# A change to a kernel

A Trainium2 kernel in raw Bass. Each change is traced through the code before it is run; then its result is given, and at the end why.

## The inputs

From the reference program:

~~~python
kernel_name = 'mk_adj_resnorm_d1_adj_r2_20b569'
_drawn_inputs = setup_inputs
def setup_inputs(seed: int=0):
    np.random.seed(seed)
    _w = jnp.asarray
    def _rec_inputs():
        import jax
        import jax.numpy as jnp
        _gk = jax.random.key(seed)
        x = 0.0002141 + 1 * jax.random.normal(jax.random.fold_in(_gk, 1), (8192, 128), jnp.float32)
        _a = jax.random.bernoulli(jax.random.fold_in(_gk, 2), 0.000976562, (8192, 8192))
        _a = jnp.logical_or(_a, jnp.swapaxes(_a, -1, -2))
        _a = jnp.logical_or(_a, jnp.eye(8192, dtype=bool))
        adj = _a.astype(jnp.int32)
        return (x, adj)
    x, adj = _rec_inputs()
    def _L0_gnn_setup():
        import jax, jax.numpy as jnp
        import numpy as np
        N, IN_DIM, OUT_DIM, K = (3072, 128, 32, 4)
        NEG_SLOPE = 0.2
        key = jax.random.key(seed)
        k1, k2, k3, k4 = jax.random.split(key, 4)
        h = jax.random.normal(k1, (N, IN_DIM), dtype=jnp.float32)
        adj = jax.random.randint(k2, (N, N), 0, 2, dtype=jnp.int32)
        W = jax.random.normal(k3, (OUT_DIM * K, IN_DIM), dtype=jnp.float32) * (1.414 / np.sqrt(IN_DIM))
        a = jax.random.normal(k4, (K, 2 * OUT_DIM), dtype=jnp.float32) * (1.414 / np.sqrt(OUT_DIM))
        return {'h': h, 'adj': adj, 'W': W, 'a': a}
    _L0_gnn_all = _L0_gnn_setup()
    _L0_gnn_in = {k: v for k, v in _L0_gnn_all.items() if k in ('W', 'a')}
    del _L0_gnn_all
    return {'x': x, 'adj': adj, 'L0_gnn_W': _L0_gnn_in['W'], 'L0_gnn_a': _L0_gnn_in['a']}
def setup_inputs(seed=0):
    import zlib
    import numpy as np
    out = dict(_drawn_inputs(seed))
    spreads = {}
    factors = {}
    for name, (base, spread) in spreads.items():
        noise = np.random.default_rng([zlib.crc32(name.encode()), seed]).standard_normal(out[name].shape)
        drawn = base * np.exp(spread * noise) if base else spread * noise
        out[name] = jnp.asarray(drawn.astype(out[name].dtype))
    for name, factor in factors.items():
        out[name] = (out[name] * factor).astype(out[name].dtype)
    return out
~~~

## The kernel

This version passes the check below.

~~~python
from contextlib import ExitStack
import concourse.bass as bass
from concourse import mybir
def gat_layernorm(nc, x, adj, W, a, out):
    fp32, bf16, fp16, i32 = mybir.dt.float32, mybir.dt.bfloat16, mybir.dt.float16, mybir.dt.int32
    ALU = mybir.AluOpType
    ACT = mybir.ActivationFunctionType
    AX = mybir.AxisListType
    P = 128
    N, D_IN = x.shape
    HEADS, D_OUT = a.shape[0], a.shape[1] // 2
    D_ALL = HEADS * D_OUT
    SLOPE, EPS = 0.2, 1e-5
    STEEP = 2.0 ** 40
    EXPONENT_BITS = 0x7F800000
    TINY = 1e-37
    IB = 4
    ROWS = IB * P
    GROUPS = N // ROWS
    JB = N // P
    TJ = 4
    OCT = 8
    OCTS = JB // OCT
    XT = N // ROWS
    NB = 4
    NM = 2 * NB
    HC = D_OUT + 1
    BP, FP = 3, 2
    BC, FC = BP * HC, FP * HC
    CH = BC + FC
    CHUNKS = IB * HEADS
    PER_BANK = 512 // CH
    BANKS = -(-CHUNKS // PER_BANK)
    DVE_BANKS = BANKS // 2
    ACT_BANKS = BANKS - DVE_BANKS
    USED = PER_BANK * CH
    ACT_HEADS = 3
    LIGHT = (2, 6)
    PC = D_ALL + 2 * HEADS
    ctx = ExitStack()
    with ctx:
        def sb(name, shape, dt):
            return ctx.enter_context(nc.sbuf_tensor(name, shape, dt))
        def sem(name):
            return ctx.enter_context(nc.semaphore(name))
        G_words = sb("G", [P, JB, HEADS * BC], bf16)
        G = G_words[:, :, :].rearrange("p j (h s c) -> p j h s c", h=HEADS, s=BP)
        F = sb("F", [P, JB, HEADS, FP, HC], fp16)
        M = sb("M", [P, JB, HEADS, FP, HC], fp16)
        s_all = sb("s_all", [P, 2, HEADS, ROWS], fp32)
        adj_t = sb("adj_t", [P, 2, IB, OCT * P], bf16)
        mask = sb("mask", [P, NM, ROWS], bf16)
        step = sb("step", [P, NB, ACT_HEADS, ROWS], bf16)
        T = sb("T", [P, NB, HEADS, ROWS], bf16)
        xr = sb("xr", [P, 2, IB, D_IN], fp32)
        res, y = xr[:, 0], xr[:, 1]
        T_words = T[:, :, :, :].rearrange("p n h r -> p (n h r)").bitcast(fp32)
        w_sb, identf, proj = T_words[:, 0:D_IN], T_words[:, D_IN:D_IN + P], T_words[:, D_IN + P:D_IN + P + PC]
        a_blk = sb("a_blk", [P, 2 * HEADS], fp32)
        identb = sb("identb", [P, P], bf16)
        zeros = sb("zeros", [P, 2], bf16)
        d_act = sb("d_act", [P, OCT, ACT_HEADS], fp32)
        d_dve = sb("d_dve", [P, OCT, 2], fp32)
        s_row = T_words[0:HEADS, 512:512 + 2 * ROWS].rearrange("p (n r) -> p n r", n=2)
        sd = sb("sd", [P, JB, 2 * HEADS], fp32)
        d_steep, d_neg = sd[:, :, 0:HEADS], sd[:, :, HEADS:2 * HEADS]
        Bv, Fv = (s_all[:, 1, h, 0:JB * HEADS].rearrange("p (j h) -> p j h", h=HEADS) for h in range(2))
        alpha = sb("alpha", [P, JB, HEADS], fp32)
        beta = sb("beta", [P, JB, HEADS], fp32)
        d_part = sb("d_part", [P, HEADS], fp32)
        d_max = sb("d_max", [P, HEADS], fp32)
        wh_part = sb("wh_part", [P, 2 * XT], fp32)
        wh_big = sb("wh_big", [P, 2], fp32)
        sigma = sb("sigma", [P, 2], fp32)
        late = sb("late", [P, CHUNKS * CH], fp32)
        wide = late[:, 0:2 * TJ * HEADS * 2 * HC].rearrange("p (n t h k c) -> p n t h k c", n=2, t=TJ, h=HEADS, k=2)
        xT = late[:, 0:2 * ROWS].rearrange("p (n r) -> p n r", n=2)
        acc_sb = late[:, :].rearrange("p (k c) -> p k c", c=CH)
        rden = sb("rden", [P, IB, HEADS], fp32)
        stats = sb("stats", [P, IB, 6], fp32)
        mv = sb("mv", [P, IB, 2], fp32)
        rstd = sb("rstd", [P, IB], fp32)
        eps_t = sb("eps_t", [P, 1], fp32)
        half_t = sb("half_t", [P, IB], fp32)
        Wh = G_words[:, :, :].bitcast(fp32)[:, :, 0:D_ALL]
        bank = [ctx.enter_context(nc.psum_tensor(f"bank{n}", [P, 512], fp32)) for n in range(8)]
        acc, tr, sp = bank[0:BANKS], bank[BANKS:8], bank[BANKS - 2:BANKS]
        trb = [t[:, :].bitcast(bf16) for t in tr]
        sT = nc.dram_tensor("sT_scratch", [HEADS, N], fp32, kind="Internal").ap()
        x_v = x.rearrange("(t b p) f -> t p b f", b=IB, p=P)
        o_v = out.rearrange("(t b p) f -> t p b f", b=IB, p=P)
        adj_v = adj.rearrange("(g b p) (c n) -> g c p b n", b=IB, p=P, n=OCT * P)
        sT_v = sT.rearrange("h (t n) -> t h n", n=ROWS)
        consts_set = sem("consts_set")
        w_loaded = sem("w_loaded")
        x_loaded = [sem(f"x_loaded{n}") for n in range(2)]
        xT_psum = sem("xT_psum")
        xT_copied = sem("xT_copied")
        wT_psum = sem("wT_psum")
        proj_set = sem("proj_set")
        wh_psum = sem("wh_psum")
        wh_copied = sem("wh_copied")
        s_copied = sem("s_copied")
        s_stored = sem("s_stored")
        s_loaded = [sem(f"s_loaded{n}") for n in range(2)]
        d_part_set = sem("d_part_set")
        d_max_set = sem("d_max_set")
        args_set = sem("args_set")
        exps_set = sem("exps_set")
        wide_set = sem("wide_set")
        part_set = sem("part_set")
        f_set = sem("f_set")
        m_set = sem("m_set")
        rest1_set = sem("rest1_set")
        rest2_set = sem("rest2_set")
        adj_loaded = [sem(f"adj_loaded{n}") for n in range(2)]
        transposed = sem("transposed")
        mask_set = sem("mask_set")
        step_pool_set = sem("step_pool_set")
        step_set = sem("step_set")
        d_act_set = sem("d_act_set")
        d_dve_set = sem("d_dve_set")
        T_dve = sem("T_dve")
        T_act = sem("T_act")
        T_pool = sem("T_pool")
        early_done = sem("early_done")
        block_done = sem("block_done")
        acc_done = sem("acc_done")
        acc_dve = sem("acc_dve")
        acc_act = sem("acc_act")
        res_loaded = sem("res_loaded")
        top_set = sem("top_set")
        sums_set = sem("sums_set")
        var_set = sem("var_set")
        rstd_set = sem("rstd_set")
        y_set = sem("y_set")
        stored = sem("stored")
        dve_chain = sem("dve_chain")
        def chunks_of(b):
            return min(PER_BANK, CHUNKS - b * PER_BANK)
        def counts(eng, q, n):
            return [q + k + 1 if isinstance(q, int) else eng.snap(q + k + 1) for k in range(n)]
        block = ctx.enter_context(nc.Block())
        LEAD = NB
        def done(n):
            return n + LEAD
        @block.sync
        def _(sync):
            sync.sem_inc(stored, 16 * LEAD)
            sync.sem_inc(s_stored, 16 * LEAD)
            sync.dma_start(w_sb, W[:, :]).then_inc(w_loaded, 16)
            sync.wait_ge(consts_set, 1)
            for h in range(HEADS):
                for side in range(2):
                    sync.dma_start(a_blk[h * D_OUT:(h + 1) * D_OUT, side * HEADS + h:side * HEADS + h + 1],
                                   a[h:h + 1, side * D_OUT:(side + 1) * D_OUT].rearrange("o n -> n o")
                                   ).then_inc(w_loaded, 16)
            def x_tile(t, n, waits):
                if waits:
                    sync.wait_ge(xT_psum, t - 1)
                sync.dma_start(xr[:, n], x_v[t]).then_inc(x_loaded[n], 16)
            def s_store(t, n):
                sync.wait_ge(s_copied, done(t + 1))
                sync.dma_start(sT_v[t], s_row[:, n]).then_inc(s_stored, 16)
            x_tile(0, 0, False)
            x_tile(1, 1, False)
            with sync.Fori(0, XT // 2 - 1) as u:
                t = 2 * u
                for n in range(2):
                    x_tile(t + n + 2, n, True)
                    s_store(t + n, n)
            for n in range(2):
                s_store(XT - 2 + n, n)
            sync.wait_ge(s_stored, 16 * done(XT))
            def load_s(g, n):
                src = sT_v[g].unsqueeze(0).to_broadcast([P, HEADS, ROWS])
                sync.dma_start(s_all[:, n], src).then_inc(s_loaded[n], 16)
            load_s(0, 0)
            def group(g, n, first=False, last=False):
                if not first:
                    sync.wait_ge(y_set, done(g))
                    sync.dma_start(o_v[g - 1], y).then_inc(stored, 16)
                else:
                    sync.wait_ge(part_set, done(3 * (JB // TJ)))
                if not last:
                    load_s(g + 1, 1 - n)
                sync.dma_start(res, x_v[g]).then_inc(res_loaded, 16)
            group(0, 0, first=True)
            with sync.Fori(0, GROUPS // 2 - 1) as u:
                g = 2 * u + 1
                group(g, 1)
                group(g + 1, 0)
            group(GROUPS - 1, 1, last=True)
            sync.wait_ge(y_set, done(GROUPS))
            sync.dma_start(o_v[GROUPS - 1], y).then_inc(stored, 16)
            sync.wait_ge(stored, 16 * done(GROUPS))
        @block.gpsimd
        def _(pool):
            pool.sem_inc(T_pool, LEAD)
            for n in range(2):
                nc.gpsimd.dma_start(adj_t[:, n], adj_v[0, n]).then_inc(adj_loaded[n], 16)
            nc.gpsimd.memset(a_blk[:, :], 0.0)
            nc.gpsimd.memset(zeros[:, :], 0.0)
            nc.gpsimd.memset(eps_t[:, :], EPS)
            nc.gpsimd.memset(half_t[:, :], -0.5)
            nc.gpsimd.memset(identb[:, :], 0.0)
            nc.gpsimd.memset(identf, 0.0).then_inc(consts_set, 1)
            pool.wait_ge(consts_set, 1)
            nc.gpsimd.affine_select(out=identb[:, :], in_=identb[:, :], compare_op=ALU.not_equal, fill=1.0,
                                    base=0, pattern=[[-1, P]], channel_multiplier=1).then_inc(consts_set, 1)
            nc.gpsimd.affine_select(out=identf, in_=identf, compare_op=ALU.not_equal, fill=1.0,
                                    base=0, pattern=[[-1, P]], channel_multiplier=1).then_inc(consts_set, 1)
            pool.wait_ge(d_part_set, 1)
            nc.gpsimd.partition_all_reduce(d_max[:, :], d_part[:, :], P, bass.bass_isa.ReduceOp.max).then_inc(d_max_set, 1)
            pool.wait_ge(d_part_set, 2)
            nc.gpsimd.partition_all_reduce(wh_big[:, 1:2], wh_big[:, 0:1], P, bass.bass_isa.ReduceOp.max).then_inc(d_max_set, 1)
            with pool.Fori(0, JB // TJ // 2) as u:
                m = 2 * u
                for n in range(2):
                    pool.wait_ge(part_set, done(3 * m + n + 3))
                    nc.gpsimd.tensor_tensor(wide[:, n, :, :, 0], wide[:, n, :, :, 0], G[:, bass.ds((m + n) * TJ, TJ), :, 1, :],
                                            ALU.subtract).then_inc(rest2_set, 1)
            def load_tile(g, c, t, n):
                pool.wait_ge(transposed, (t - 1) * OCT)
                nc.gpsimd.dma_start(adj_t[:, n], adj_v[g, c]).then_inc(adj_loaded[n], 16)
            def inverse_deviation(g):
                pool.wait_ge(var_set, g + 1)
                nc.gpsimd.tensor_tensor(rstd[:, :], mv[:, :, 1], half_t[:, :], ALU.pow).then_inc(rstd_set, 1)
            def add_parts(g):
                top, low = acc_sb[:, :, 0:HC], acc_sb[:, :, BC:BC + HC]
                pool.wait_ge(acc_act, done((g + 1) * ACT_BANKS))
                pool.wait_ge(acc_dve, done((g + 1) * DVE_BANKS))
                nc.gpsimd.tensor_tensor(top, top, acc_sb[:, :, HC:2 * HC], ALU.add).then_inc(top_set, 1)
                nc.gpsimd.tensor_tensor(low, low, acc_sb[:, :, BC + HC:CH], ALU.add)
                pool.wait_ge(top_set, g + 1)
                nc.gpsimd.tensor_tensor(top, top, acc_sb[:, :, 2 * HC:BC], ALU.add).then_inc(sums_set, 1)
            def octet(g, o, half, load=True, next_group=False, sums_of=None, rstd_of=None):
                if load:
                    g_next, o_next = (g + 1, 0) if next_group else (g, o + 1)
                    load_tile(g_next, o_next, g * OCTS + o + 1, 1 - half)
                nth = counts(pool, g * JB + o * OCT, OCT)
                for k in range(OCT):
                    pool.wait_ge(mask_set, nth[k])
                    pool.wait_ge(block_done if k in LIGHT else early_done, nth[k])
                    pool.wait_ge(step_pool_set, nth[k])
                    for h in range(2 if k in LIGHT else 1):
                        last = nc.gpsimd.tensor_tensor(T[:, k % NB, h], step[:, k % NB, h], mask[:, k % NM], ALU.mult)
                    last.then_inc(T_pool, 1)
                    if k == 3 and sums_of is not None:
                        add_parts(sums_of)
                    if k == 3 and rstd_of is not None:
                        inverse_deviation(rstd_of)
            def group(g, first=False, last=False):
                octet(g, 0, 0, load=not first, sums_of=None if first else g - 1)
                octet(g, 1, 1, rstd_of=None if first else g - 1)
                with pool.Fori(1, OCTS // 2 - 1) as u:
                    for half in range(2):
                        octet(g, 2 * u + half, half)
                octet(g, OCTS - 2, 0)
                octet(g, OCTS - 1, 1, load=not last, next_group=True)
            group(0, first=True)
            with pool.Fori(1, GROUPS - 1) as g:
                group(g)
            group(GROUPS - 1, last=True)
            add_parts(GROUPS - 1)
            inverse_deviation(GROUPS - 1)
        @block.scalar
        def _(act):
            for ready in (step_set, part_set, xT_copied, s_copied, acc_act):
                act.sem_inc(ready, LEAD)
            act.wait_ge(wT_psum, 1)
            nc.scalar.copy(proj, sp[0][:, 0:PC]).then_inc(proj_set, 1)
            with act.Fori(0, XT // 2) as u:
                t = 2 * u
                for n in range(2):
                    act.wait_ge(xT_psum, t + n + 1)
                    if n == 0:
                        act.wait_ge(wh_psum, done(t))
                    nc.scalar.copy(xT[:, n], tr[n][:, :]).then_inc(xT_copied, 1)
                for n in range(2):
                    act.wait_ge(wh_psum, done(t + n + 1))
                    act.wait_ge(s_stored, 16 * done(t))
                    nc.scalar.copy(s_row[:, n], sp[n][0:HEADS, :]).then_inc(s_copied, 1)
            act.wait_ge(args_set, 1)
            nc.scalar.activation(Bv[:, :, :], Bv[:, :, :], ACT.Exp)
            nc.scalar.activation(Fv[:, :, :], Fv[:, :, :], ACT.Exp, scale=SLOPE)
            nc.scalar.activation(alpha[:, :, :], alpha[:, :, :], ACT.Exp)
            nc.scalar.activation(beta[:, :, :], beta[:, :, :], ACT.Exp).then_inc(exps_set, 1)
            with act.Fori(0, JB // TJ // 2) as u:
                m = 2 * u
                for part, ready in ((0, wide_set), (1, rest1_set), (2, rest2_set)):
                    for n in range(2):
                        act.wait_ge(ready, m + n + 1)
                        blk = bass.ds((m + n) * TJ, TJ)
                        last = nc.scalar.copy(G[:, blk, :, part, :], wide[:, n, :, :, 0])
                        if part == 0:
                            last = nc.scalar.activation(F[:, blk, :, 0, :], wide[:, n, :, :, 1], ACT.Copy,
                                                        scale=sigma[:, 0:1])
                        last.then_inc(part_set, 1)
            def octet(g, o, n, after_first=None):
                nth = counts(act, g * JB + o * OCT, OCT)
                act.wait_ge(step_set, nth[0] + (LEAD - 1))
                nc.scalar.copy(d_act[:, :, :], d_steep[:, bass.ds(o * OCT, OCT), 0:ACT_HEADS]).then_inc(d_act_set, 1)
                act.wait_ge(d_act_set, g * OCTS + o + 1)
                for k in range(OCT):
                    act.wait_ge(T_act, nth[k])
                    act.wait_ge(T_pool, nth[k])
                    heads = ACT_HEADS - (k in LIGHT)
                    for h in range(heads):
                        last = nc.scalar.activation(step[:, k % NB, h], s_all[:, n, h], ACT.Sigmoid, scale=STEEP,
                                                    bias=d_act[:, k, h:h + 1])
                        if h == (k in LIGHT):
                            last.then_inc(step_pool_set, 1)
                        elif h == (0 if k in LIGHT else heads - 1):
                            last.then_inc(step_set, 1)
                    if k == 0 and after_first is not None:
                        take_sums(after_first)
            def take_sums(g):
                act.wait_ge(acc_done, g + 1)
                act.wait_ge(y_set, done(g))
                for b in range(DVE_BANKS, BANKS):
                    n_ch = chunks_of(b)
                    nc.scalar.copy(late[:, b * USED:b * USED + n_ch * CH], acc[b][:, 0:n_ch * CH]).then_inc(acc_act, 1)
            def group(g, n, first=False):
                act.wait_ge(s_loaded[n], 8 * (g + 2 - n))
                octet(g, 0, n, None if first else g - 1)
                with act.Fori(1, OCTS) as o:
                    octet(g, o, n)
            group(0, 0, first=True)
            with act.Fori(0, GROUPS // 2 - 1) as u:
                g = 2 * u + 1
                group(g, 1)
                group(g + 1, 0)
            group(GROUPS - 1, 1)
            take_sums(GROUPS - 1)
        @block.vector
        def _(dve):
            links = [0]
            def link(ins):
                links[0] += 1
                ins.then_inc(dve_chain, 1)
                return links[0]
            for ready in (T_act, T_dve, wh_copied, acc_dve, y_set):
                dve.sem_inc(ready, LEAD)
            with dve.Fori(0, XT // 2) as u:
                t = 2 * u
                for n in range(2):
                    dve.wait_ge(wh_psum, done(t + n + 1))
                    for half in range(2):
                        src = acc[2 * n + half][:, 0:2 * PC].rearrange("p (b c) -> p b c", b=2)
                        blk = bass.ds((t + n) * IB + 2 * half, 2)
                        nc.vector.tensor_copy(Wh[:, blk, :], src[:, :, 0:D_ALL])
                        nc.vector.tensor_reduce(wh_part[:, bass.ds(2 * (t + n) + half, 1)], src[:, :, 0:D_ALL], AX.XY,
                                                ALU.max, apply_absolute_value=True)
                        nc.vector.tensor_copy(sd[:, blk, :], src[:, :, D_ALL:PC]).then_inc(wh_copied, 1)
            dve.wait_ge(wh_copied, done(2 * XT))
            s_c, d_c = sd[:, :, 0:HEADS], sd[:, :, HEADS:2 * HEADS]
            nc.vector.tensor_reduce(d_part[:, :], d_c.rearrange("p j h -> p h j"), AX.X, ALU.max).then_inc(d_part_set, 1)
            dve.wait_ge(dve_chain, link(nc.vector.tensor_reduce(wh_big[:, 0:1], wh_part[:, :], AX.X, ALU.max)))
            nc.vector.tensor_scalar(wh_big[:, 0:1], wh_big[:, 0:1], 1.0, None, ALU.max).then_inc(d_part_set, 1)
            dve.wait_ge(d_max_set, 1)
            D_b = d_max[:, :].unsqueeze(1).to_broadcast([P, JB, HEADS])
            nc.vector.tensor_tensor(Bv[:, :, :], d_c, D_b, ALU.subtract)
            nc.vector.tensor_tensor(Fv[:, :, :], d_c, D_b, ALU.subtract)
            dve.wait_ge(dve_chain, link(nc.vector.tensor_tensor(alpha[:, :, :], s_c, D_b, ALU.add)))
            dve.wait_ge(dve_chain, link(nc.vector.scalar_tensor_tensor(
                beta[:, :, :], alpha[:, :, :], SLOPE, alpha[:, :, :], ALU.mult, ALU.max)))
            zs = late[:, 0:JB * HEADS].rearrange("p (j h) -> p j h", h=HEADS)
            dve.wait_ge(dve_chain, link(nc.vector.tensor_tensor(zs, alpha[:, :, :], beta[:, :, :], ALU.subtract)))
            dve.wait_ge(dve_chain, link(nc.vector.scalar_tensor_tensor(
                beta[:, :, :], alpha[:, :, :], SLOPE, beta[:, :, :], ALU.mult, ALU.subtract)))
            dve.wait_ge(dve_chain, link(nc.vector.tensor_scalar(d_steep, d_neg, STEEP, None, ALU.mult)))
            nc.vector.tensor_scalar(d_neg, d_neg, -1.0, None, ALU.mult)
            nc.vector.tensor_copy(alpha[:, :, :], zs).then_inc(args_set, 1)
            dve.wait_ge(d_max_set, 2)
            dve.wait_ge(dve_chain, link(nc.vector.tensor_scalar(
                sigma[:, 0:1].bitcast(i32), wh_big[:, 1:2].bitcast(i32), EXPONENT_BITS, None, ALU.bitwise_and)))
            dve.wait_ge(dve_chain, link(nc.vector.tensor_scalar(sigma[:, 1:2], sigma[:, 0:1], 2.0 ** -14, None, ALU.mult)))
            dve.wait_ge(dve_chain, link(nc.vector.reciprocal(sigma[:, 0:1], sigma[:, 1:2])))
            dve.wait_ge(exps_set, 1)
            nc.vector.tensor_scalar(beta[:, :, :], beta[:, :, :], sigma[:, 1:2], -1.0, ALU.mult, ALU.mult)
            def weigh(m, n):
                blk = bass.ds((m + n) * TJ, TJ)
                wh = Wh[:, blk, :].rearrange("p j (h c) -> p j h c", h=HEADS)
                for k, v in enumerate((Bv, Fv)):
                    vb = v[:, blk, :]
                    nc.vector.tensor_copy(wide[:, n, :, :, k, D_OUT], vb)
                    last = nc.vector.tensor_tensor(wide[:, n, :, :, k, 0:D_OUT], wh,
                                                   vb.unsqueeze(3).to_broadcast([P, TJ, HEADS, D_OUT]), ALU.mult)
                last.then_inc(wide_set, 1)
            dve.wait_ge(args_set, 1)
            with dve.Fori(0, JB // TJ // 2) as u:
                m = 2 * u
                dve.wait_ge(part_set, done(3 * m))
                for n in range(2):
                    weigh(m, n)
                for n in range(2):
                    dve.wait_ge(part_set, done(3 * m + n + 1))
                    blk = bass.ds((m + n) * TJ, TJ)
                    for t in range(TJ):
                        last = nc.vector.scalar_tensor_tensor(
                            F[:, (m + n) * TJ + t, :, 1, :], wide[:, n, t, :, 1], sigma[:, 0:1],
                            F[:, (m + n) * TJ + t, :, 0, :], ALU.mult, ALU.subtract)
                    last.then_inc(f_set, 1)
                    nc.vector.tensor_tensor(wide[:, n, :, :, 0], wide[:, n, :, :, 0], G[:, blk, :, 0, :],
                                            ALU.subtract).then_inc(rest1_set, 1)
            dve.wait_ge(f_set, JB // TJ)
            nc.vector.tensor_scalar(M[:, :, :, :, :], F[:, :, :, :, :], -1.0, None, ALU.mult).then_inc(m_set, 1)
            def take_mask(k, nth):
                dve.wait_ge(transposed, nth)
                nc.vector.tensor_scalar(mask[:, k % NM], trb[k % 2][:, 0:ROWS], 0.0, None,
                                        ALU.not_equal).then_inc(mask_set, 1)
            def octet(g, o, n, ahead=True):
                nth = counts(dve, g * JB + o * OCT, OCT + 1)
                dve.wait_ge(T_dve, nth[0] + (LEAD - 1))
                nc.vector.tensor_copy(d_dve[:, :, :], d_neg[:, bass.ds(o * OCT, OCT), 2:HEADS]).then_inc(d_dve_set, 1)
                dve.wait_ge(d_dve_set, g * OCTS + o + 1)
                for k in range(OCT):
                    b = k % NB
                    dve.wait_ge(mask_set, nth[k])
                    dve.wait_ge(early_done, nth[k])
                    def whole(h):
                        return nc.vector.scalar_tensor_tensor(T[:, b, h], s_all[:, n, h], d_dve[:, k, h - 2:h - 1],
                                                              mask[:, k % NM], ALU.is_ge, ALU.mult)
                    whole(3).then_inc(T_dve, 1)
                    if k + 1 < OCT or ahead:
                        take_mask(k + 1, nth[k + 1])
                    dve.wait_ge(block_done, nth[k])
                    if k in LIGHT:
                        whole(2).then_inc(T_act, 1)
                    else:
                        dve.wait_ge(step_set, nth[k] + LEAD)
                        nc.vector.tensor_tensor(T[:, b, 1:ACT_HEADS], step[:, b, 1:ACT_HEADS],
                                                mask[:, k % NM].unsqueeze(1).to_broadcast([P, ACT_HEADS - 1, ROWS]),
                                                ALU.mult).then_inc(T_act, 1)
                    yield
            def finish(g):
                got = [0]
                def wait_last(ins):
                    got[0] += 1
                    ins.then_inc(dve_chain, 1)
                    dve.wait_ge(dve_chain, CHAIN0 + g * CHAIN_STEP + got[0])
                rows = bass.ds(g * IB, IB)
                def per_row(v, width):
                    return v.rearrange("p b h -> p (b h)").unsqueeze(2).to_broadcast([P, CHUNKS, width])
                top, low = acc_sb[:, :, 0:HC], acc_sb[:, :, BC:BC + HC]
                for _ in range(3):
                    yield
                dve.wait_ge(sums_set, g + 1)
                nc.vector.tensor_tensor(low, low, per_row(beta[:, rows, :], HC), ALU.mult)
                wait_last(nc.vector.tensor_tensor(top, top, per_row(alpha[:, rows, :], HC), ALU.mult))
                yield
                wait_last(nc.vector.tensor_tensor(top, top, low, ALU.add))
                yield
                wait_last(nc.vector.tensor_scalar(rden[:, :, :], top[:, :, D_OUT].rearrange("p (b h) -> p b h", h=HEADS),
                                                  TINY, None, ALU.max))
                wait_last(nc.vector.reciprocal(rden[:, :, :], rden[:, :, :]))
                dve.wait_ge(stored, 16 * done(g))
                wait_last(nc.vector.tensor_tensor(y.rearrange("p b (h c) -> p (b h) c", h=HEADS), top[:, :, 0:D_OUT],
                                                  per_row(rden[:, :, :], D_OUT), ALU.mult))
                yield
                dve.wait_ge(res_loaded, 16 * g + 16)
                wait_last(nc.vector.tensor_tensor(y, y, res, ALU.add))
                yield
                for b in range(IB):
                    last = nc.vector.bn_stats(stats[:, b], y[:, b])
                wait_last(last)
                yield
                for b in range(IB):
                    last = nc.vector.bn_aggr(mv[:, b], stats[:, b])
                wait_last(last)
                nc.vector.tensor_scalar(mv[:, :, 1], mv[:, :, 1], EPS, None, ALU.add).then_inc(var_set, 1)
                yield
                yield
                dve.wait_ge(rstd_set, g + 1)
                for b in range(IB):
                    last = nc.vector.tensor_scalar(y[:, b], y[:, b], mv[:, b, 0:1], rstd[:, b:b + 1],
                                                   ALU.subtract, ALU.mult)
                last.then_inc(y_set, 1)
            CHAIN0, CHAIN_STEP = links[0], 8
            def take_sums(g):
                dve.wait_ge(acc_done, g + 1)
                for b in range(DVE_BANKS):
                    nc.vector.tensor_copy(late[:, b * USED:(b + 1) * USED], acc[b][:, 0:USED]).then_inc(acc_dve, 1)
            def group(g, n, first=False, last=False):
                dve.wait_ge(s_loaded[n], 8 * (g + 2 - n))
                steps = octet(g, 0, n)
                next(steps)
                if first:
                    for _ in steps:
                        pass
                else:
                    take_sums(g - 1)
                    closing = finish(g - 1)
                    for steps in (steps, octet(g, 1, n)):
                        for _ in steps:
                            next(closing, None)
                    for _ in closing:
                        pass
                with dve.Fori(1 if first else 2, OCTS - last) as o:
                    for _ in octet(g, o, n):
                        pass
                if last:
                    for _ in octet(g, OCTS - 1, n, ahead=False):
                        pass
            take_mask(0, 1)
            group(0, 0, first=True)
            with dve.Fori(0, GROUPS // 2 - 1) as u:
                g = 2 * u + 1
                group(g, 1)
                group(g + 1, 0)
            group(GROUPS - 1, 1, last=True)
            take_sums(GROUPS - 1)
            for _ in finish(GROUPS - 1):
                pass
        @block.tensor
        def _(pe):
            for ready in (early_done, block_done, wh_psum):
                pe.sem_inc(ready, LEAD)
            pe.wait_ge(consts_set, 3)
            pe.wait_ge(w_loaded, 16 * (1 + 2 * HEADS))
            nc.tensor.transpose(sp[0][:, 0:P], w_sb, identf)
            nc.tensor.matmul(sp[0][:, P:PC], w_sb, a_blk[:, :], start=True, stop=True).then_inc(wT_psum, 1)
            pe.wait_ge(proj_set, 1)
            with pe.Fori(0, XT // 2) as u:
                t = 2 * u
                for n in range(2):
                    pe.wait_ge(x_loaded[n], 8 * t + 16)
                    pe.wait_ge(xT_copied, done(t))
                    for b in range(IB):
                        last = nc.tensor.transpose(tr[n][:, b * P:(b + 1) * P], xr[:, n, b], identf)
                    last.then_inc(xT_psum, 1)
                for n in range(2):
                    pe.wait_ge(xT_copied, done(t + n + 1))
                    if n == 0:
                        pe.wait_ge(wh_copied, done(2 * t))
                        pe.wait_ge(s_copied, done(t))
                    for b in range(IB):
                        nc.tensor.matmul(acc[2 * n + b // 2][:, (b % 2) * PC:(b % 2 + 1) * PC],
                                         xT[:, n, b * P:(b + 1) * P], proj, start=True, stop=True)
                    nc.tensor.matmul(sp[n][0:HEADS, :], proj[:, D_ALL:D_ALL + HEADS], xT[:, n],
                                     start=True, stop=True).then_inc(wh_psum, 1)
            def transpose_block(pair, half, k, nth=None):
                b = k % 2
                pair, half = (pair + 1, 0) if half and k >= OCT else (pair, half + k // OCT)
                if k % OCT == 0:
                    pe.wait_ge(adj_loaded[half], 16 * pair + 16)
                if nth is not None:
                    pe.wait_ge(mask_set, nth[k - 2])
                for r in range(IB):
                    last = nc.tensor.transpose(trb[b][:, r * P:(r + 1) * P],
                                               adj_t[:, half, r, k % OCT * P:(k % OCT + 1) * P], identb[:, :])
                last.then_inc(transposed, 1)
            G_flat = G_words[:, :, :].rearrange("p j c -> p (j c)")
            F_flat = F[:, :, :, :, :].rearrange("p j h s c -> p (j h s c)")
            M_flat = M[:, :, :, :, :].rearrange("p j h s c -> p (j h s c)")
            def chunk(r, h):
                n = r * HEADS + h
                return acc[n // PER_BANK], n % PER_BANK * CH
            def add_block(g_at, f_at, k, nth):
                b = k % NB
                def add(lhsT, flat, start, width, dst):
                    return nc.tensor.matmul(dst, lhsT, flat[:, bass.ds(start, width)], start=False, stop=False,
                                            skip_group_check=True)
                pe.wait_ge(mask_set, nth[k])
                for r in range(IB):
                    h = 0
                    while h < HEADS:
                        bank_h, col = chunk(r, h)
                        n = min(HEADS - h, PER_BANK - col // CH)
                        dst = bank_h[:, col:col + n * CH].rearrange("p (n c) -> p n c", c=CH)[:, :, BC:CH]
                        add(mask[:, k % NM, r * P:(r + 1) * P], M_flat, f_at + (k * HEADS + h) * FC, n * FC, dst)
                        h += n
                for heads, ready, free in (([3], T_dve, None),
                                           ([0, 1] if k in LIGHT else [0], T_pool, early_done),
                                           ([2] if k in LIGHT else [1, 2], T_act, block_done)):
                    pe.wait_ge(ready, nth[k] + LEAD)
                    for h in heads:
                        for flat, at, width, first in ((G_flat, g_at, BC, 0), (F_flat, f_at, FC, BC)):
                            for r in range(IB):
                                bank_h, col = chunk(r, h)
                                last = add(T[:, b, h, r * P:(r + 1) * P], flat, at + (k * HEADS + h) * width, width,
                                           bank_h[:, col + first:col + first + width])
                    if free is not None:
                        last.then_inc(free, 1)
            def octet(g, u, half, ahead=True):
                o, pair = 2 * u + half, g * (OCTS // 2) + u
                nth = counts(pe, g * JB + o * OCT, OCT)
                g_at, f_at = o * (OCT * HEADS * BC), o * (OCT * HEADS * FC)
                if not isinstance(o, int):
                    g_at, f_at = pe.snap(g_at), pe.snap(f_at)
                for k in range(OCT):
                    if k + 2 < OCT or ahead:
                        transpose_block(pair, half, k + 2, nth)
                    add_block(g_at, f_at, k, nth)
            def open_sums(g):
                pe.wait_ge(acc_dve, done(g * DVE_BANKS))
                pe.wait_ge(acc_act, done(g * ACT_BANKS))
                for b in range(BANKS):
                    nc.tensor.matmul(acc[b][:, USED:USED + 2], identb[:, :], zeros[:, :], start=True, stop=False,
                                     skip_group_check=True)
            def close_sums():
                for b in range(BANKS):
                    last = nc.tensor.matmul(acc[b][:, USED:USED + 2], identb[:, :], zeros[:, :], start=False, stop=True,
                                            skip_group_check=True)
                last.then_inc(acc_done, 1)
            pe.wait_ge(m_set, 1)
            pe.wait_ge(part_set, done(3 * (JB // TJ)))
            pe.wait_ge(s_copied, done(XT))
            for k in range(2):
                transpose_block(0, 0, k)
            with pe.Fori(0, GROUPS - 1) as g:
                open_sums(g)
                with pe.Fori(0, OCTS // 2) as u:
                    for half in range(2):
                        octet(g, u, half)
                close_sums()
            open_sums(GROUPS - 1)
            with pe.Fori(0, OCTS // 2 - 1) as u:
                for half in range(2):
                    octet(GROUPS - 1, u, half)
            for half in range(2):
                octet(GROUPS - 1, OCTS // 2 - 1, half, ahead=half == 0)
            close_sums()
_INS = ["x", "adj", "L0_gnn_W", "L0_gnn_a"]
def kernel(**inputs):
    import numpy as np
    import concourse.bacc as bacc
    from concourse.bass_utils import run_bass_kernel_spmd
    nc = bacc.Bacc("TRN2", target_bir_lowering=False, num_devices=1)
    arrays, args = {}, []
    for name in _INS:
        v = np.ascontiguousarray(inputs[name])
        arrays[f"in_{name}"] = v
        args.append(nc.dram_tensor(f"in_{name}", v.shape, mybir.dt.from_np(v.dtype), kind="ExternalInput").ap())
    shape = inputs["x"].shape
    args.append(nc.dram_tensor("out", shape, mybir.dt.float32, kind="ExternalOutput").ap())
    gat_layernorm(nc, *args)
    r = run_bass_kernel_spmd(nc, [arrays], core_ids=[0])
    return r.results[0]["out"]
~~~

## The check

Each version is built for the chip and then run in the instruction-level simulator with its race detector on. The run must end, and the outputs must be finite and agree with the reference within bounds. A version can fail by a data race, a semaphore race, a deadlock, NaN or inf, wrong values, a read of memory that it has not written, or a refusal by the build. The simulator fills memory that was never written with NaN and refuses most reads of bytes that still belong to an earlier tile.

## Change 1, to the kernel above

~~~diff
--- before.py
+++ after.py
@@ -246,9 +246,9 @@
                     for h in range(2 if k in LIGHT else 1):
                         last = nc.gpsimd.tensor_tensor(T[:, k % NB, h], step[:, k % NB, h], mask[:, k % NM], ALU.mult)
                     last.then_inc(T_pool, 1)
-                    if k == 3 and sums_of is not None:
+                    if k == 5 and sums_of is not None:
                         add_parts(sums_of)
-                    if k == 3 and rstd_of is not None:
+                    if k == 5 and rstd_of is not None:
                         inverse_deviation(rstd_of)
             def group(g, first=False, last=False):
                 octet(g, 0, 0, load=not first, sums_of=None if first else g - 1)
@@ -297,7 +297,7 @@
                             last = nc.scalar.activation(F[:, blk, :, 0, :], wide[:, n, :, :, 1], ACT.Copy,
                                                         scale=sigma[:, 0:1])
                         last.then_inc(part_set, 1)
-            def octet(g, o, n, after_first=None):
+            def octet(g, o, n, sums_of=None):
                 nth = counts(act, g * JB + o * OCT, OCT)
                 act.wait_ge(step_set, nth[0] + (LEAD - 1))
                 nc.scalar.copy(d_act[:, :, :], d_steep[:, bass.ds(o * OCT, OCT), 0:ACT_HEADS]).then_inc(d_act_set, 1)
@@ -313,8 +313,8 @@
                             last.then_inc(step_pool_set, 1)
                         elif h == (0 if k in LIGHT else heads - 1):
                             last.then_inc(step_set, 1)
-                    if k == 0 and after_first is not None:
-                        take_sums(after_first)
+                    if k == 3 and sums_of is not None:
+                        take_sums(sums_of)
             def take_sums(g):
                 act.wait_ge(acc_done, g + 1)
                 act.wait_ge(y_set, done(g))
@@ -485,7 +485,8 @@
             def group(g, n, first=False, last=False):
                 dve.wait_ge(s_loaded[n], 8 * (g + 2 - n))
                 steps = octet(g, 0, n)
-                next(steps)
+                for _ in range(2):
+                    next(steps)
                 if first:
                     for _ in steps:
                         pass
@@ -557,7 +558,7 @@
             def chunk(r, h):
                 n = r * HEADS + h
                 return acc[n // PER_BANK], n % PER_BANK * CH
-            def add_block(g_at, f_at, k, nth):
+            def add_block(g_at, f_at, k, nth, opening=None):
                 b = k % NB
                 def add(lhsT, flat, start, width, dst):
                     return nc.tensor.matmul(dst, lhsT, flat[:, bass.ds(start, width)], start=False, stop=False,
@@ -567,6 +568,8 @@
                     h = 0
                     while h < HEADS:
                         bank_h, col = chunk(r, h)
+                        if opening is not None and col == 0:
+                            open_sums(opening, (r * HEADS + h) // PER_BANK)
                         n = min(HEADS - h, PER_BANK - col // CH)
                         dst = bank_h[:, col:col + n * CH].rearrange("p (n c) -> p n c", c=CH)[:, :, BC:CH]
                         add(mask[:, k % NM, r * P:(r + 1) * P], M_flat, f_at + (k * HEADS + h) * FC, n * FC, dst)
@@ -583,7 +586,7 @@
                                            bank_h[:, col + first:col + first + width])
                     if free is not None:
                         last.then_inc(free, 1)
-            def octet(g, u, half, ahead=True):
+            def octet(g, u, half, ahead=True, opening=False):
                 o, pair = 2 * u + half, g * (OCTS // 2) + u
                 nth = counts(pe, g * JB + o * OCT, OCT)
                 g_at, f_at = o * (OCT * HEADS * BC), o * (OCT * HEADS * FC)
@@ -592,13 +595,14 @@
                 for k in range(OCT):
                     if k + 2 < OCT or ahead:
                         transpose_block(pair, half, k + 2, nth)
-                    add_block(g_at, f_at, k, nth)
-            def open_sums(g):
-                pe.wait_ge(acc_dve, done(g * DVE_BANKS))
-                pe.wait_ge(acc_act, done(g * ACT_BANKS))
-                for b in range(BANKS):
-                    nc.tensor.matmul(acc[b][:, USED:USED + 2], identb[:, :], zeros[:, :], start=True, stop=False,
-                                     skip_group_check=True)
+                    add_block(g_at, f_at, k, nth, g if opening and k == 0 else None)
+            def open_sums(g, b):
+                if b < DVE_BANKS:
+                    pe.wait_ge(acc_dve, done(g * DVE_BANKS) - DVE_BANKS + 1 + b)
+                else:
+                    pe.wait_ge(acc_act, done(g * ACT_BANKS) - ACT_BANKS + 1 + b - DVE_BANKS)
+                nc.tensor.matmul(acc[b][:, USED:USED + 2], identb[:, :], zeros[:, :], start=True, stop=False,
+                                 skip_group_check=True)
             def close_sums():
                 for b in range(BANKS):
                     last = nc.tensor.matmul(acc[b][:, USED:USED + 2], identb[:, :], zeros[:, :], start=False, stop=True,
@@ -609,19 +613,19 @@
             pe.wait_ge(s_copied, done(XT))
             for k in range(2):
                 transpose_block(0, 0, k)
-            with pe.Fori(0, GROUPS - 1) as g:
-                open_sums(g)
-                with pe.Fori(0, OCTS // 2) as u:
+            def group(g, last=False):
+                for half in range(2):
+                    octet(g, 0, half, opening=half == 0)
+                with pe.Fori(1, OCTS // 2 - last) as u:
                     for half in range(2):
                         octet(g, u, half)
+                if last:
+                    for half in range(2):
+                        octet(g, OCTS // 2 - 1, half, ahead=half == 0)
                 close_sums()
-            open_sums(GROUPS - 1)
-            with pe.Fori(0, OCTS // 2 - 1) as u:
-                for half in range(2):
-                    octet(GROUPS - 1, u, half)
-            for half in range(2):
-                octet(GROUPS - 1, OCTS // 2 - 1, half, ahead=half == 0)
-            close_sums()
+            with pe.Fori(0, GROUPS - 1) as g:
+                group(g)
+            group(GROUPS - 1, last=True)
 _INS = ["x", "adj", "L0_gnn_W", "L0_gnn_a"]
 def kernel(**inputs):
     import numpy as np
~~~

### Trace

1. Hunks in order.
 - Pool `octet`: `add_parts` and `inverse_deviation` move from k==3 to k==5 (`late`, `mv`, `rstd`; sems acc_act, acc_dve, sums_set, var_set, rstd_set).
 - Scalar `octet`: parameter renamed `sums_of`; `take_sums` moves from after k==0 to after k==3 (banks 3-5, `late`, acc_act).
 - Vector `group`: two `next(steps)` instead of one before `take_sums`; this also shifts `finish` by one block.
 - Tensor `add_block`: new `opening`; calls `open_sums(opening, bank)` where col == 0.
 - Tensor `octet`: passes `opening` only at k == 0.
 - `open_sums(g, b)`: one bank, with its own wait.
 - Tensor loops: octets 0 and 1 peeled, `Fori(1, OCTS // 2 - last)`, one `group` function.

2. Constants. HC=33, BC=99, FC=66, CH=165, CHUNKS=16, PER_BANK=3, BANKS=6, DVE_BANKS=ACT_BANKS=3, USED=495, GROUPS=16, JB=64, OCTS=8, LEAD=NB=4.

3. Is every bank opened once, before its first accumulate? Run the M loop at k=0.
 - r=0: h=0 is chunk 0, bank 0 col 0, opens 0, n=3; h=3 is chunk 3, bank 1 col 0, opens 1, n=1.
 - r=1: h=0 is chunk 4, bank 1 col 165, n=2; h=2 is chunk 6, bank 2 col 0, opens 2, n=2.
 - r=2: h=0 is chunk 8, bank 2 col 330, n=1; h=1 is chunk 9, opens 3, n=3.
 - r=3: h=0 is chunk 12, opens 4, n=3; h=3 is chunk 15, opens 5, n=1.
 All six open before any write to the same bank, and the T products come after the M loop. The opener writes columns 495:497 with `start=True`; the Trainium skill's PSUM page says the first matmul clears the bits of its whole bank, so the following `start=False` matmuls overwrite, then add. Other banks keep their bits. Closed.

4. Are the per-bank wait values right? `done(g * 3) - 3 + 1 + b` = 3g+2+b. The semaphore starts with LEAD=4, and group g-1's copy of bank b brings it to 4+3(g-1)+b+1 = 3g+2+b. Equal. For g=0 the waits are 2, 3, 4, met by the lead of 4. g=1: 5, 6, 7. g=15: 47, 48, 49. The scalar side has b-DVE_BANKS and its copies run in order 3, 4, 5, so it matches the same way. Each semaphore is raised by one engine with in-order copies, so no other increment can meet a wait early.

5. Can PE now collide with the copies? PE may write bank 0 while Vector reads bank 1. These are separate banks, and each is entered only after its own copy's completion increment. `dst` never spans two banks, since n is capped by PER_BANK - col // CH. Copies wait on `acc_done`, carried by the last closing matmul; the skill states that matmuls complete in program order. For group 0 the earlier projection reads of these banks are covered by `part_set`, `m_set` and `s_copied` waits still ahead of the loop. Closed.

6. Does Vector's second step before `take_sums` hang? Let q=64g. Vector k=1 issues `take_mask(2, nth[2])`, which needs transposed >= q+3. PE's octet 0, k=0 runs `transpose_block(pair, half, 2, nth)` before `add_block`; it waits mask_set >= q+1, which the previous octet's ahead mask supplied. Under the old order the opener stood before that transpose; now it stands after, so the value arrives. Other k=1 waits: early_done and block_done >= q+2 mean q-2 finished blocks, all of the previous group; step_set >= q+2+4 needs Scalar's k=1, issued before Scalar's `take_sums`. Closed.

7. Does Scalar reach its k=3 with PE parked at the opener? Scalar k=3 waits T_act and T_pool >= q+4, less the lead: q products, all from earlier groups. So k=0..3 need nothing of the present group from PE. Then `take_sums` needs acc_done >= g, which PE gave before entering group g, and y_set for finish(g-2), completed in group g-1. PE's banks 3-5 then open. Closed with no cycle.

8. Vector after its sums: k=2 needs `take_mask(3)`, transposed >= q+4, at PE's block 1. That needs block 0 complete: its T_dve and T_act come from Vector k=0, its T_pool from Pool k=0, and the opener from steps 6 and 7. Available.

9. Does the shifted `finish` meet the shifted Pool work? `next(closing)` #1 now follows octet 0 k=2. The three plain yields are at k=2, 3, 4; `sums_set` is waited for after the k=5 body. Pool produces it after its own k=5, which needs mask_set >= q+6 (mask 5, issued in Vector's k=4), early_done >= q+6 (PE blocks 0 and 1), and step_pool_set >= q+6 (Scalar k=5, which needs T_act and T_pool counts of q+2). All precede Vector's wait. Vector's own k=5 needs transposed q+7, from PE's k=4; that requires block 3, whose Pool product precedes `add_parts`. Closed.

10. The normalisation pair is tighter. Numbering: #4 at k=5 sums, #5 k=6, #6 k=7, #7 octet 1 k=0 residual, #8 k=1 stats, #9 k=2 aggregate and var_set, #10 k=3 empty, #11 after k=4: waits rstd_set. Pool issues `inverse_deviation` after its k=5 in octet 1. Could Pool's k=5 need Vector's k=5? Mask 5 is written in Vector's k=4 body by `take_mask(k + 1, ...)`, before the wait. early_done needs PE blocks 0 and 1; step_pool_set for k=5 needs T_act count two blocks into the octet. Transposed for mask 5 comes at PE's k=3, after block 2, whose products exist. So Pool passes k=5, and var_set was already raised at k=2. No cycle.

11. Is `late` safe? Scalar overwrites its part only after y_set of finish(g-2); Vector's overwrite follows the `wait_last` waits of its own finish. Pool's add_parts waits full acc_act and acc_dve counts. `finish` still has eight `wait_last` calls, matching CHAIN_STEP. `s_all` reload hangs on y_set, which follows acc_act of this group and so all of Scalar's previous-group reads. Closed.

12. Peeled tensor loops. Octets 0,1 then u=1..3 for ordinary groups gives 8; last group u=1,2 plus u=3 in Python gives 8, with `ahead` false only in the final half. o is a Python int in the peeled octets, so g_at and f_at are ints, a form the former last octet also used; `nth` is snapped when g is a register. `open_sums` is defined before any call runs. `OCTS // 2 - last` with a bool yields 4 or 3. Operands of the opener are as before. The first group's Vector path drains the remaining six steps after two; 8 in all.

13. Weighing: no fault was found. The riskiest new access is PE's start-flag write to each bank while the other banks are still being copied; it is closed by the per-bank wait 3g+2+b. The riskiest ordering, rstd_set against Pool's k=5, is closed by mask 5 being issued in Vector's k=4. The forecast is that the version passes.

Verdict before the run: it passes the check (chance of passing: 92 in 100).

### Result

The version passed the check.

## Why change 1 passed

A near version deadlocked:

~~~text
DeadlockException: Deadlock detected!
simulate(): machine quiescent with 14 timeline(s) still parked — deadlock:
  Core 0: DVE waits for PE, PE waits for DVE.
  The program has branches, so an instruction said to be still to come may never run.
  Core 0: DVE is stuck at I-2475 (TensorScalarPtr, kernel.py:411): transposed (Sem126) is 67 and must be >= 68. PE I-3607 (Matmult, kernel.py:552) adds 1 on each pass of its loop, and PE is stuck in that loop at I-3614; 77 more instructions would add to it.
  Core 0: PE is stuck at I-3614 (Matmult, kernel.py:604): acc_dve (Sem138) is 4 and must be >= 5. DVE I-2479 (TensorCopy, kernel.py:484) would add 1, but comes 2 instructions after
~~~

From that version to this one:

~~~diff
--- before.py
+++ after.py
@@ -486,5 +486,5 @@
                 dve.wait_ge(s_loaded[n], 8 * (g + 2 - n))
                 steps = octet(g, 0, n)
-                for _ in range(3):
+                for _ in range(2):
                     next(steps)
                 if first:
~~~

The tightest place is Vector's second block before `take_sums(g - 1)`. With q = 64g, its k=1 body calls `take_mask(k + 1, nth[k + 1])`, which needs `transposed` at q+3. PE can supply that: in `octet`, `transpose_block(pair, half, k + 2, nth)` stands before `add_block`, so the block-2 transpose is issued before the new `open_sums` can park PE. Vector then reaches its copies, and `acc_dve` opens banks 0 to 2. `for _ in range(2):` keeps Vector within this one transpose of lead.

The near version has `range(3)`. Its k=2 body needs `transposed` at q+4, which PE raises only at its own k=1, after block 0. At g=1 the message shows exactly this. `transposed` is 67 (2 + 64 + 1) and must be 68. PE is stuck because `acc_dve` is 4 and must be 5, which is `done(g * DVE_BANKS) - DVE_BANKS + 1 + b` for g=1, b=0. The copy that would add 1 comes after Vector's stuck mask.

The rule comes from the code, and the message confirms it: each engine runs its own stream in order, so two engines must not each wait for an increment that the other issues only after its own wait.

On a chip. No chip run of this version is shown, and a pass in the simulator leaves that open.

The trace in hindsight. Step 6 decided the case: the k=1 mask needs q+3, and PE issues that transpose before the opener. Step 8 gives the counterpart, `take_mask(3)` needing q+4 at PE's block 1, which is the cycle of the near version.

The pass also settles for the simulator the tight pair of step 10, `rstd_set` after Vector's k=4 against Pool's k=5, and the per-bank waits of step 4; the value 5 printed for g=1 agrees with 3g+2. Step 13 names the PE bank opening as the riskiest access. Its wait is right, and the ordering in step 6 was the one that a single extra `next(steps)` breaks.

To carry over. When accumulator copies are delayed by some blocks in one engine's stream, count how many blocks that engine can finish while the matmul engine is parked waiting for those copies. Include the look-ahead transpose or mask each block asks for.
